# Layout of the dispatched token rows: row width, positions of the four routing fields, and the load that brings those fields back per tile

A Trainium2 kernel in raw Bass, reviewed for correctness before it was run.

## The reference

~~~python
import numpy as np
import jax
import jax.numpy as jnp
def _softmax(x, axis=-1):
    return jax.nn.softmax(x, axis=axis)
def _gelu(x):
    return jax.nn.gelu(x, approximate=True)
def _silu(x):
    return jax.nn.silu(x)
def _sigmoid(x):
    return jax.nn.sigmoid(x)
def _layernorm(x, axis=-1, eps=1e-05):
    m = jnp.mean(x, axis=axis, keepdims=True)
    v = jnp.var(x, axis=axis, keepdims=True)
    return (x - m) / jnp.sqrt(v + eps)
def _scatter_add(tgt, idx, src, axis=0):
    return tgt.at[idx].add(src)
def _segment_sum(src, seg, n):
    return jax.ops.segment_sum(src, seg, n)
kernel_name = 'mk_flamingo_gated_d1_seqx_r4_712323'
def setup_inputs(seed: int=0):
    np.random.seed(seed)
    _w = jnp.asarray
    def _rec_inputs():
        import jax
        import jax.numpy as jnp
        _rk = jax.random.key(seed)
        x = -0.000125 + 0.9999 * jax.random.normal(jax.random.fold_in(_rk, 1), (2, 1024, 256), jnp.float32)
        _lenS = 1024 - jax.random.randint(jax.random.fold_in(_rk, 7), (2,), 0, max(1, 1024 // 4) + 1, jnp.int32)
        _lenS2 = 77 - jax.random.randint(jax.random.fold_in(_rk, 8), (2,), 0, max(1, 77 // 4) + 1, jnp.int32)
        _ctx_1024P = jax.random.normal(jax.random.fold_in(_rk, 11), (2, 16, 256), jnp.float32)
        _ctx_1024c = jax.random.dirichlet(jax.random.fold_in(_rk, 511), 0.3 * jnp.ones((16,), jnp.float32), (2, 77))
        _ctx_1024t = jnp.einsum('bsk,bkd->bsd', _ctx_1024c, _ctx_1024P)
        _ctx_1024t = _ctx_1024t * jax.lax.rsqrt(jnp.mean(jnp.square(_ctx_1024t)) + 1e-12) * 0.953939
        ctx_1024 = -1.52775e-05 + 0.999936 * (_ctx_1024t + 0.3 * jax.random.normal(jax.random.fold_in(_rk, 611), (2, 77, 256), jnp.float32))
        _validS = jnp.arange(1024)[None, :] < _lenS[:, None]
        _validS2 = jnp.arange(77)[None, :] < _lenS2[:, None]
        _causal = jnp.tril(jnp.ones((1024, 1024), dtype=bool))
        mask_BxS2_bk0 = jnp.logical_not(jnp.broadcast_to(_validS2[:, :], (2, 77)))
        _g = jax.random.normal(jax.random.fold_in(_rk, 9001), (2, 1), jnp.float32)
        _g = jnp.sign(_g) * jnp.maximum(jnp.abs(_g), 1.0) + (_g == 0) * 1.0
        g_xattn = _g[0]
        g_ffn = _g[1]
        return (x, ctx_1024, mask_BxS2_bk0, g_xattn, g_ffn)
    x, ctx_1024, mask_BxS2_bk0, g_xattn, g_ffn = _rec_inputs()
    def _L0_xattn_setup():
        import jax, jax.numpy as jnp
        import numpy as np
        B, L1, L2, H = (16, 512, 512, 256)
        key = jax.random.key(seed)
        kx, ky, km, kw, kb = jax.random.split(key, 5)
        x = jax.random.normal(kx, (B, L1, H), dtype=jnp.float32)
        y = jax.random.normal(ky, (B, L2, H), dtype=jnp.float32)
        y_mask = jax.random.randint(km, (B, L2), 0, 8) == 0
        stdv = 1.0 / np.sqrt(H)
        W = jax.random.uniform(kw, (H, H), minval=-stdv, maxval=stdv, dtype=jnp.float32)
        b = jax.random.uniform(kb, (H,), minval=-stdv, maxval=stdv, dtype=jnp.float32)
        return {'x': x, 'y': y, 'y_mask': y_mask, 'W': W, 'b': b}
    _L0_xattn_all = _L0_xattn_setup()
    _L0_xattn_in = {k: v for k, v in _L0_xattn_all.items() if k in ('W', 'b')}
    del _L0_xattn_all
    def _L0_ffn_setup():
        import jax, jax.numpy as jnp
        import numpy as np
        E = 8
        TOPK = 2
        H = 256
        I = 256
        ISH = I * 2
        B, S = (2, 256)
        key = jax.random.key(seed)
        ks = jax.random.split(key, 7)
        s = 0.02
        return {'hidden_states': jax.random.normal(ks[0], (B, S, H), jnp.float32), 'w_router': jax.random.normal(ks[1], (H, E), jnp.float32) * s, 'fc1_w': jax.random.normal(ks[2], (E, H, 2 * I), jnp.float32) * s, 'fc2_w': jax.random.normal(ks[3], (E, I, H), jnp.float32) * s, 'gate_w': jax.random.normal(ks[4], (H, ISH), jnp.float32) * s, 'up_w': jax.random.normal(ks[5], (H, ISH), jnp.float32) * s, 'down_w': jax.random.normal(ks[6], (ISH, H), jnp.float32) * s}
    _L0_ffn_all = _L0_ffn_setup()
    _L0_ffn_in = {k: v for k, v in _L0_ffn_all.items() if k in ('w_router', 'fc1_w', 'fc2_w', 'gate_w', 'up_w', 'down_w')}
    del _L0_ffn_all
    return {'x': x, 'ctx_1024': ctx_1024, 'mask_BxS2_bk0': mask_BxS2_bk0, 'g_xattn': g_xattn, 'g_ffn': g_ffn, 'L0_xattn_W': _L0_xattn_in['W'], 'L0_xattn_b': _L0_xattn_in['b'], 'L0_ffn_w_router': _L0_ffn_in['w_router'], 'L0_ffn_fc1_w': _L0_ffn_in['fc1_w'], 'L0_ffn_fc2_w': _L0_ffn_in['fc2_w'], 'L0_ffn_gate_w': _L0_ffn_in['gate_w'], 'L0_ffn_up_w': _L0_ffn_in['up_w'], 'L0_ffn_down_w': _L0_ffn_in['down_w']}
def reference(x, ctx_1024, mask_BxS2_bk0, g_xattn, g_ffn, L0_xattn_W, L0_xattn_b, L0_ffn_w_router, L0_ffn_fc1_w, L0_ffn_fc2_w, L0_ffn_gate_w, L0_ffn_up_w, L0_ffn_down_w):
    import jax
    import jax.numpy as jnp
    def _L0_xattn_ref(x, y, y_mask, W, b):
        import jax, jax.numpy as jnp
        import numpy as np
        B, L1, L2, H = (16, 512, 512, 256)
        x_proj = jax.nn.relu(jnp.einsum('bih,oh->bio', x, W) + b)
        y_proj = jax.nn.relu(jnp.einsum('bjh,oh->bjo', y, W) + b)
        scores = jnp.einsum('bih,bjh->bij', x_proj, y_proj)
        scores = jnp.where(y_mask[:, None, :], -jnp.inf, scores)
        alpha = jax.nn.softmax(scores, axis=-1)
        matched_seq = jnp.einsum('bij,bjh->bih', alpha, y)
        return matched_seq
    def _L0_ffn_ref(hidden_states, w_router, fc1_w, fc2_w, gate_w, up_w, down_w):
        import jax, jax.numpy as jnp
        import numpy as np
        E = 8
        TOPK = 2
        H = 256
        I = 256
        ISH = I * 2
        B, S = (2, 256)
        orig_shape = hidden_states.shape
        x = hidden_states.reshape(-1, orig_shape[-1])
        logits = x @ w_router
        top_logits, top_idx = jax.lax.top_k(logits, TOPK)
        scores = jax.nn.softmax(top_logits, axis=-1)
        flat_idx = top_idx.reshape(-1)
        sorted_idx = jnp.argsort(flat_idx)
        permuted = x[sorted_idx // TOPK]
        eid = flat_idx[sorted_idx]
        out_perm = jnp.zeros((permuted.shape[0], orig_shape[-1]), x.dtype)
        for e in range(E):
            m = (eid == e).astype(x.dtype)[:, None]
            h1 = permuted * m @ fc1_w[e]
            proj, gate = jnp.split(h1, 2, axis=-1)
            out_perm = out_perm + jax.nn.silu(proj) * gate @ fc2_w[e]
        unperm = jnp.zeros_like(out_perm).at[sorted_idx].set(out_perm)
        moe_out = (unperm.reshape(-1, TOPK, orig_shape[-1]) * scores[:, :, None]).sum(axis=1)
        moe_out = moe_out.reshape(orig_shape)
        shared = jax.nn.silu(hidden_states @ gate_w) * (hidden_states @ up_w) @ down_w
        return moe_out + shared
    x = x + jnp.tanh(g_xattn[0]) * _L0_xattn_ref(_layernorm(x, axis=-1), ctx_1024, mask_BxS2_bk0, L0_xattn_W, L0_xattn_b)
    x = x + jnp.tanh(g_ffn[0]) * _L0_ffn_ref(_layernorm(x, axis=-1), L0_ffn_w_router, L0_ffn_fc1_w, L0_ffn_fc2_w, L0_ffn_gate_w, L0_ffn_up_w, L0_ffn_down_w)
    return x
_drawn_inputs = setup_inputs
def setup_inputs(seed=0):
    import zlib
    import numpy as np
    out = dict(_drawn_inputs(seed))
    spreads = {}
    factors = {'L0_ffn_w_router': 7.616,
     'L0_ffn_fc1_w': 6.574,
     'L0_ffn_fc2_w': 6.602,
     'L0_ffn_gate_w': 3.303,
     'L0_ffn_up_w': 3.307,
     'L0_ffn_down_w': 3.268}
    for name, (base, spread) in spreads.items():
        noise = np.random.default_rng([zlib.crc32(name.encode()), seed]).standard_normal(out[name].shape)
        drawn = base * np.exp(spread * noise) if base else spread * noise
        out[name] = jnp.asarray(drawn.astype(out[name].dtype))
    for name, factor in factors.items():
        out[name] = (out[name] * factor).astype(out[name].dtype)
    return out
~~~

## The kernel before

This version passed the check below.

Parts that the change does not touch are left out, as marked.

~~~python
import concourse.bass as bass
from concourse import mybir
from contextlib import ExitStack
F32 = mybir.dt.float32
F32R = mybir.dt.float32r
BF16 = mybir.dt.bfloat16
U16 = mybir.dt.uint16
I32 = mybir.dt.int32
U8 = mybir.dt.uint8
ALU = mybir.AluOpType
ACT = mybir.ActivationFunctionType
X = mybir.AxisListType.X
P = 128
B, S, D = 2, 1024, 256
J = 77
E, I = 8, 256
F = 512
TOK = B * S
NT = TOK // P
TB = S // P
NG = 8
GT = NT // NG
GN = GT * P
K = D // P
FC = F // P
NS = 4
SN = TOK // NS
ST = SN // P
UNITS = NS * FC
REGION = TOK + P
PAD_ROW = E * REGION
ROW = D + 4
F0, F1, F2, F3 = D // 2, D // 2 + 1, ROW - 2, ROW - 1
N_TILES = (2 * TOK + E * (P - 1)) // P
NOWHERE = 1.0e6
BIG = 1.0e30
EPS = 1e-5
SCH = 6
WCH = 3 * E
CHUNKS = SCH + WCH
SLOTS = 4
LOADS = 8
SMALL = 2 + K + K * E
NH = 2
HT = NT // NH
IN_A = 7
HELD = 2
U0 = UNITS - HELD
MID = tuple(IN_A + 2 * i for i in range(5))
LAST = tuple(range(CHUNKS - 3, CHUNKS))
LATER = {3: 1, 4: 1, 5: 1, 6: 1, 7: 1, 8: 1, 9: 2, 10: 2, 11: 2, 12: 3}
ORDER = list(range(SCH + 8)) + list(range(SCH + 12, CHUNKS)) + list(range(SCH + 8, SCH + 12))
def build(nc, x, ctx_t, ctx_in, mask, small, W_t, chunks, out):
    rows = nc.dram_tensor("rows", [PAD_ROW + P, 2 * ROW], U16).ap()
    halves = rows.rearrange("s (h c) -> (s h) c", h=2)
    parts = nc.dram_tensor("parts", [2 * TOK, D], F32).ap()
    x_v = x.rearrange("b (p t) d -> b p t d", t=TB)
    out_v = out.rearrange("b (p t) d -> b p t d", t=TB)
    parts_v = parts.rearrange("(k g p t) d -> k g p t d", k=2, g=NS, t=ST)
    with ExitStack() as ctx:
        here = [16640]
        def at_byte(name, shape, dt, byte):
            return nc.alloc_sbuf_tensor_at(name, shape, dt, offset=byte)
        def sb(name, shape, dt=F32):
            n = 1
            for d in shape[1:]:
                n *= d
            n *= 2 if dt in (BF16, U16) else 1 if dt is U8 else 4
            h = at_byte(name, shape, dt, here[0])
            here[0] += (n + 31) // 32 * 32
            return h
        def sem(name):
            return ctx.enter_context(nc.semaphore(name))
        ew_hi_at = here[0]
        ew_hi = sb("ew_hi", [P, WCH, 512], F32R)
        ew_lo_at = here[0]
        ew_lo = sb("ew_lo", [P, WCH, 512], F32R)
        sw_at = here[0]
        sw_hi = sb("sw_hi", [P, SCH, 512], F32R)
        sw_lo = sb("sw_lo", [P, SCH, 512], F32R)
        acc = sb("acc", [P, NT, D])
        hrows_at = here[0]
        hwords = sb("hwords", [P, NT + GT, 2 * ROW], U16)
        hrows = hwords[:].bitcast(F32)
        hsplit = hrows.rearrange("p i (k c) -> p i k c", k=K)
        hword = hwords[:].rearrange("p i (k c h) -> p i k c h", k=K, h=2)
        hplane = hwords[:].rearrange("p i (h c) -> p i h c", h=2)
        xt = at_byte("xt", [P, LOADS, K, P], F32, hrows_at)
        xinfo = at_byte("xinfo", [P, LOADS, 4], F32, hrows_at + LOADS * 1024)
        ht_hi_at = here[0]
        ht_hi = sb("ht_hi", [P, K, TOK], F32R)
        ht_lo_at = here[0]
        ht_lo = sb("ht_lo", [P, K, TOK], F32R)
        act = sb("act", [P, 2, 512])
        act_hi_at = here[0]
        act_hi = sb("act_hi", [P, 2, 512], F32R)
        act_lo_at = here[0]
        act_lo = sb("act_lo", [P, 2, 512], F32R)
        sw_raw = at_byte("sw_raw", [P, SCH, 512], F32, sw_at + SCH * 2048)
        ew_raw = at_byte("ew_raw", [P, WCH, 512], F32, ew_lo_at)
        a1 = ew_hi_at + 12 * 2048
        xn = [at_byte(f"xn{i}", [P, GT, D], F32, a1 + 2048 * i) for i in range(2)]
        xt_hi = [at_byte(f"xt_hi{i}", [P, K, GN], F32R, a1 + 4096 + 2048 * i) for i in range(2)]
        xt_lo = [at_byte(f"xt_lo{i}", [P, K, GN], F32R, act_lo_at + 2048 * i) for i in range(2)]
        xp = [at_byte(f"xp{i}", [P, K, GN], F32, a1 + 8192 + 2048 * i) for i in range(2)]
        wt = at_byte("wt", [P, K, D], F32, a1 + 12288)
        wt_hi = at_byte("wt_hi", [P, K, D], F32R, act_hi_at)
        wt_lo = at_byte("wt_lo", [P, K, D], F32R, act_hi_at + 2048)
        y_raw = at_byte("y_raw", [J, B, D], F32, a1 + 14336)
        y_lo = at_byte("y_lo", [J, B, D], F32R, a1 + 14336)
        y_hi = at_byte("y_hi", [J, B, D], F32R, ew_hi_at + 6 * 2048)
        yT = at_byte("yT", [P, K, B * J], F32, a1 + 16384)
        yp = at_byte("yp", [P, K, B * J], F32, a1 + 17664)
        a2 = a1 + 18944
        s_in = [at_byte(f"s_in{i}", [P, GT, J], F32, a2 + 640 * i) for i in range(2)]
        eT_hi = [at_byte(f"eT_hi{i}", [J, GN], F32R, a2 + 1280 + 1024 * i) for i in range(2)]
        eT_lo = [at_byte(f"eT_lo{i}", [J, GN], F32R, ew_hi_at + 7 * 2048 + 1024 * i) for i in range(2)]
        mbias = at_byte("mbias", [P, B, J], F32, a2 + 3328)
        mrow = at_byte("mrow", [P, B, J], U8, a2 + 3968)
        a3 = ew_hi_at + 8 * 2048
        lgx = at_byte("lgx", [P, HT, 2 * E], F32, a3)
        lg = at_byte("lg", [P, HT, E], F32, a3 + 512)
        qa = at_byte("qa", [P, HT, E], F32, a3 + 768)
        oh = at_byte("oh", [P, 2, HT, E], F32, a3 + 1024)
        place = at_byte("place", [P, HT, E], F32, a3 + 1536)
        q = at_byte("q", [P, 2, HT, E], F32, a3 + 1792)
        cmp9 = at_byte("cmp9", [P, N_TILES, E + 1], F32, a3 + 4096)
        cmp9b = at_byte("cmp9b", [P, N_TILES, E + 1], F32, a3 + 4096 + 1408)
        m_xt_hi = at_byte("m_xt_hi", [P, 2, D], F32R, ht_hi_at)
        m_xt_lo = at_byte("m_xt_lo", [P, 2, D], F32R, ht_hi_at + 2048)
        y_out = at_byte("y_out", [P, SLOTS, D], F32, ht_hi_at + 8192)
        low_buf = at_byte("low_buf", [P, NT, D], F32, ew_hi_at)
        high_buf = at_byte("high_buf", [P, NT, D], F32, ew_hi_at + 16384)
        ident = sb("ident", [P, P])
        ones = sb("ones", [P, P], BF16)
        before = sb("before", [P, P], BF16)
        sm = sb("sm", [P, SMALL])
        bcol = sm[:, 2:2 + K]
        wr_raw = sm[:, 2 + K:].rearrange("p (k e) -> p k e", e=E)
        wr = sb("wr", [P, K, 2 * E], F32R)
        tg = sb("tg", [P, 2])
        tgh = sb("tgh", [P, 2])
        half = sb("half", [P, GT * 2])
        st1 = sb("st1", [P, NT, 6])
        mv1 = sb("mv1", [P, NT, 2])
        nm1 = sb("nm1", [P, NT])
        ve1 = sb("ve1", [P, NT])
        rs1 = sb("rs1", [P, NT])
        st2 = sb("st2", [P, NT, 6])
        mv2 = sb("mv2", [P, NT, 2])
        nm2 = sb("nm2", [P, NT])
        ve2 = sb("ve2", [P, NT])
        rs2 = sb("rs2", [P, NT])
        nb2 = sb("nb2", [P, NT])
        s_max = sb("s_max", [P, NT])
        s_sum = sb("s_sum", [P, NT])
        s_inv = sb("s_inv", [P, NT])
        pick = sb("pick", [P, NT, E], BF16)
        mx = sb("mx", [P, 2, NT])
        idx = sb("idx", [P, 2, NT])
        wsm = sb("wsm", [P, 4, NT])
        slotf = sb("slotf", [P, 2, HT])
        slot = sb("slot", [P, NH, 2, HT], I32)
        e_m8 = sb("e_m8", [P, E])
        e_reg = sb("e_reg", [P, E])
        tix = sb("tix", [P, N_TILES])
        e9 = sb("e9", [P, E + 1])
        down3 = sb("down3", [P, SLOTS])
        cnt = sb("cnt", [P, E])
        cnti = sb("cnti", [P, 3, E], I32)
        cum = sb("cum", [P, 5, E])
        turns_f = sb("turns_f", [P, 2, SLOTS])
        turns_i = sb("turns_i", [P, 2, SLOTS], I32)
        turns_n = sb("turns_n", [P, 2, SLOTS], I32)
        t_exp = sb("t_exp", [P, N_TILES])
        t_expm = sb("t_expm", [P, N_TILES])
        t_w = sb("t_w", [P, N_TILES], I32)
        t_off = sb("t_off", [P, N_TILES], I32)
        t_offf = sb("t_offf", [P, N_TILES])
        dst_tmp = sb("dst_tmp", [P, N_TILES])
        dst = sb("dst", [P, N_TILES], I32)
        w_t = sb("w_t", [P, N_TILES])
        pad_rows = sb("pad_rows", [P, ROW])
        assert here[0] <= 229376, here[0]
        bank = [ctx.enter_context(nc.psum_tensor(f"bank{i}", [P, 512], F32)) for i in range(8)]
        GU = ((bank[0], bank[1]), (bank[2], bank[3]))
        BD = ((bank[4], bank[7]), (bank[5], bank[6]), (bank[4], bank[7]), (bank[5], bank[6]))
        BP = (bank[1], bank[7])
        M_H, M_Y, M_A = (bank[2], bank[3]), (bank[4], bank[7]), bank[1]
        names = """const_i const_c const_r const_m stats1 mean1 mean_first var_first rstd_first pre1 rstd1 xn_first xn_ready yp_ps yp_r tanh_g tg_half mask_b wr_h wr_l
            xt_ps xt_h xt_l wt_h wt_l y_h y_l xp_ps xp sc_ps sc_in sc_max sc_exp eT_ps eT_h eT_l mt_ps s_inv resid stats2 mean2 pre2 pow2 rstd2 h_ready h_planes
            hT_ps ht_h ht_l lg_ps lg_read rt picked rank_ps placed wts low_expert w_sign w_tanh fields slots t_expm scattered pads tb tiles_known
            chunk_h chunk_lp chunk_lv gate_ps up_ps sil prod act_h act_l dn_ps dn_added
            xT_h xT_l h1_ps m_sil m_prod aT_ps aT_h aT_l y2_ps y_sb dst_t dst_f w_f
            low_added done last_ps outs""".split()
        s = {n: sem(n) for n in names}
        x_in = [sem(f"x_in{g}") for g in range(NG)]
        small_in, wt_in, yT_in, y_in, mask_in = (sem(n) for n in ("small_in", "wt_in", "yT_in", "y_in", "mask_in"))
        chunk_in = [sem(f"chunk_in{i}") for i in range(CHUNKS // 2)]
        tile_in = [sem(f"tile_in{i}") for i in range(LOADS)]
        info_in = [sem(f"info_in{i}") for i in range(LOADS)]
        part_out = [sem(f"part_out{i}") for i in range(SLOTS)]
        low_in = [sem(f"low_in{g}") for g in range(NS)]
        high_in = [sem(f"high_in{g}") for g in range(NS)]
        def after(eng, name, value):
            if not (isinstance(value, int) and value <= 0):
                eng.wait_ge(s[name], value)
        def bc_mid(ap, n):
            return ap.unsqueeze(1).broadcast_to([ap.shape[0], n, ap.shape[1]])
        def bc_last(ap, n):
            return ap.unsqueeze(2).broadcast_to([ap.shape[0], ap.shape[1], n])
        def at(t3, i):
            return t3[:, bass.ds(i, 1), :].rearrange("p a d -> p (a d)")
        def batch_of(g):
            return g // (NG // B)
        def chunk_bufs(i):
            c = ORDER[i]
            raw_, hi_, lo_ = (sw_raw, sw_hi, sw_lo) if c < SCH else (ew_raw, ew_hi, ew_lo)
            c = c if c < SCH else c - SCH
            return raw_[:, c, :], hi_[:, c, :], lo_[:, c, :]
        def by_pool(i):
            return i < IN_A or i in MID + LAST
        def chunks_at(slot_):
            return 1 if 1 <= slot_ <= IN_A else 0
        def cut_lo(eng, i):
            after(eng, "chunk_h", i + 1)
            raw_, hi_, lo_ = chunk_bufs(i)
            eng.tensor_tensor(out=lo_, in0=raw_, in1=hi_.bitcast(F32), op=ALU.subtract)\
                .then_inc(s["chunk_lp" if by_pool(i) else "chunk_lv"], 1)
        block = ctx.enter_context(nc.Block())
        @block.sync
        def _(sp):
            def load_x(g):
                b, t = g // (NG // B), GT * (g % (NG // B))
                sp.dma_start(acc[:, GT * g:GT * g + GT, :], x_v[b, :, t:t + GT, :]).then_inc(x_in[g], 16)
            sp.dma_start(acc[0:P // 2, 0:GT, :], x_v[0, 0:P // 2, 0:GT, :]).then_inc(x_in[0], 16)
            load_x(1)
            sp.dma_start(sm[:], small).then_inc(small_in, 16)
            sp.dma_start(mrow[:], mask).then_inc(mask_in, 16)
            sp.wait_ge(x_in[0], 32)
            for g in range(2, NG):
                load_x(g)
            for i in range(0, CHUNKS, 2):
                c = ORDER[i]
                to = sw_raw[:, c:c + 2, :] if c < SCH else ew_raw[:, c - SCH:c - SCH + 2, :]
                sp.dma_start(to, chunks[c:c + 2].rearrange("c p n -> p c n")).then_inc(chunk_in[i // 2], 16)
            after(sp, "const_r", 6)
            sp.dma_start(rows[PAD_ROW:PAD_ROW + P, :], pad_rows[:].bitcast(U16)).then_inc(s["pads"], 16)
            after(sp, "tb", 2)
            for e in range(E):
                c = sp.value_load(cnti[0:1, 0, e:e + 1], min_val=0, max_val=TOK)
                sp.dma_start(rows[bass.ds(c + e * REGION, P), :], pad_rows[:].bitcast(U16)).then_inc(s["pads"], 16)
            after(sp, "pads", 16 * (E + 1))
            after(sp, "tiles_known", 3)
            off = [sp.value_load(t_off[0:1, t:t + 1], min_val=0, max_val=2 * PAD_ROW) for t in range(N_TILES)]
            after(sp, "scattered", 16 * 2 * NT)
            for t in range(N_TILES):
                i = t % LOADS
                after(sp, "xT_l", t - LOADS + 1)
                after(sp, "w_f", t - LOADS + 1)
                sp.dma_start_transpose(xt[:, i].bitcast(U16), halves[bass.ds(off[t], 2 * P), 0:D]).then_inc(tile_in[i], 16)
                sp.dma_start(xinfo[:, i, :].rearrange("p (h f) -> p h f", h=2),
                             halves[bass.ds(off[t], 2 * P), D:ROW].bitcast(F32).rearrange("(p h) f -> p h f", h=2))\
                    .then_inc(info_in[i], 16)
            for part, landed, buf in ((0, low_in, low_buf), (1, high_in, high_buf)):
                least = (TOK if part == 0 else 2 * TOK) // P // SLOTS
                n = [sp.value_load(turns_n[0:1, part, p:p + 1], min_val=16 * least, max_val=16 * N_TILES)
                     for p in range(SLOTS)]
                for p in range(SLOTS):
                    sp.wait_ge(part_out[p], n[p])
                for g in range(NS):
                    if g >= 2:
                        sp.wait_ge(landed[g - 2], 16)
                    sp.dma_start(buf[:, ST * g:ST * g + ST, :], parts_v[part, g])\
                        .then_inc(landed[g], 16)
            for g in range(NS - 1):
                after(sp, "done", g + 1)
                b, t = g // (NS // B), ST * (g % (NS // B))
                sp.dma_start(out_v[b, :, t:t + ST, :], acc[:, ST * g:ST * g + ST, :]).then_inc(s["outs"], 16)
            after(sp, "dn_added", TOK // P)
            sp.dma_start(out_v[B - 1, :, TB - 2:TB, :], acc[:, NT - 2:NT, :]).then_inc(s["outs"], 16)
            for p in range(SLOTS):
                sp.wait_ge(part_out[p], 16 * ((N_TILES + SLOTS - 1 - p) // SLOTS))
            after(sp, "outs", 16 * (NS + 1))
        @block.gpsimd
        def _(pool):
            pool.memset(ident[:], 0.0).then_inc(s["const_i"], 1)
            pool.memset(half[:], -0.5).then_inc(s["const_m"], 1)
            pool.wait_ge(s["const_i"], 1)
            pool.affine_select(out=ident[:], in_=ident[:], compare_op=ALU.not_equal, fill=1.0, base=0,
                               pattern=[[-1, P]], channel_multiplier=1).then_inc(s["const_i"], 1)
            pool.wait_ge(s["const_m"], 1)
            pre = {"1": 0, "2": 0}
            def rstd(which, sl, ve, mv, nm, rs):
                n = sl.stop - sl.start
                pool.tensor_scalar(ve[:, sl], mv[:, sl, 1], EPS, None, ALU.add).then_inc(s["pre" + which], 1)
                pool.tensor_scalar(nm[:, sl], mv[:, sl, 0], -1.0, None, ALU.mult).then_inc(s["pre" + which], 1)
                pre[which] += 2
                pool.wait_ge(s["pre" + which], pre[which])
                return pool.tensor_tensor(out=rs[:, sl], in0=ve[:, sl], in1=half[:, 0:n], op=ALU.pow)
            def rstd_first(g0, g1):
                pool.wait_ge(s["mean1"], g1)
                rstd("1", slice(GT * g0, GT * g1), ve1, mv1, nm1, rs1).then_inc(s["rstd1"], g1 - g0)
            def norm_first(g):
                after(pool, "rstd1", g + 1)
                after(pool, "xt_ps", g - 1)
                for j in range(GT):
                    i = GT * g + j
                    pool.tensor_scalar(xn[g % 2][:, j, :], acc[:, i, :], nm1[:, i:i + 1], rs1[:, i:i + 1],
                                       ALU.add, ALU.mult).then_inc(s["xn_ready"], 1)
            def rstd_second(g):
                pool.wait_ge(s["mean2"], g + 1)
                sl = slice(GT * g, GT * g + GT)
                rstd("2", sl, ve2, mv2, nm2, rs2).then_inc(s["pow2"], 1)
                pool.wait_ge(s["pow2"], g + 1)
                pool.tensor_tensor(out=nb2[:, sl], in0=nm2[:, sl], in1=rs2[:, sl], op=ALU.mult).then_inc(s["rstd2"], 1)
            after(pool, "var_first", 1)
            pool.tensor_tensor(out=rs1[:, 0:1], in0=ve1[:, 0:1], in1=half[:, 0:1], op=ALU.pow)\
                .then_inc(s["rstd_first"], 1)
            after(pool, "var_first", 2)
            pool.tensor_tensor(out=rs1[:, 1:GT], in0=ve1[:, 1:GT], in1=half[:, 1:GT], op=ALU.pow)\
                .then_inc(s["rstd1"], 1)
            rstd_first(1, 2)
            pool.memset(ones[:], 1.0).then_inc(s["const_c"], 1)
            norm_first(1)
            rstd_first(2, 3)
            def constants():
                pool.wait_ge(s["const_c"], 1)
                pool.affine_select(out=before[:], in_=ones[:], compare_op=ALU.is_gt, fill=0.0, base=0,
                                   pattern=[[1, P]], channel_multiplier=-1).then_inc(s["const_c"], 1)
                for t_, step_, n_, base_, by_row in ((e_m8, 1, E, -E, 0), (e_reg, REGION, E, 0, 0),
                                                     (tix, 1, N_TILES, 0, 0), (e9, 1, E + 1, 0, 0),
                                                     (down3, -1, SLOTS, SLOTS - 1, 0)):
                    pool.iota(t_[:], pattern=[[step_, n_]], base=base_, channel_multiplier=by_row,
                              allow_small_or_imprecise_dtypes=True).then_inc(s["const_c"], 1)
                pool.iota(hrows[:, 0:NT, F0].rearrange("p (g t) -> p g t", g=NS), pattern=[[SN, NS], [1, ST]], base=0,
                          channel_multiplier=ST, allow_small_or_imprecise_dtypes=True).then_inc(s["const_r"], 1)
                pool.memset(pad_rows[:, 0:F0], 0.0).then_inc(s["const_r"], 1)
                pool.memset(pad_rows[:, F0:F1], NOWHERE).then_inc(s["const_r"], 1)
                pool.memset(pad_rows[:, F1:ROW], 0.0).then_inc(s["const_r"], 3)
            def weight_fields(h):
                sl = slice(HT * h, HT * h + HT)
                after(pool, "tg_half", 2)
                after(pool, "w_tanh", h + 1)
                pool.tensor_scalar(hrows[:, sl, F2], wsm[:, 3, sl], tgh[:, 0:1], tgh[:, 0:1], ALU.mult, ALU.add)\
                    .then_inc(s["fields"], 1)
                pool.tensor_scalar(hrows[:, sl, F3], wsm[:, 3, sl], tgh[:, 1:2], None, ALU.mult)\
                    .then_inc(s["fields"], 1)
            def scatter(h, n0, n1):
                if n0 == 0:
                    after(pool, "fields", 2 * (h + 1))
                    after(pool, "low_expert", h + 1)
                    after(pool, "const_r", 6)
                    after(pool, "slots", h + 1)
                for n in range(n0, n1):
                    k, i = n % 2, n // 2
                    after(pool, "h_planes", 2 * ((HT * h + i) // GT + 1))
                    pool.indirect_dma_start(
                        out=rows, out_offset=bass.IndirectOffsetOnAxis(ap=slot[:, h, k, i:i + 1], axis=0),
                        in_=hwords[:, HT * h + i, :], in_offset=None, bounds_check=PAD_ROW - 1, oob_is_err=False,
                    ).then_inc(s["scattered"], 16)
            done = 0
            for t in range(NG):
                if t + 2 < NG:
                    norm_first(t + 2)
                if 0 <= t - 2:
                    rstd_second(t - 2)
                if t + 3 < NG:
                    rstd_first(t + 3, t + 4)
                if t == 0:
                    constants()
                for i in range(done, done + chunks_at(t - 1)):
                    cut_lo(pool, i)
                done += chunks_at(t - 1)
            for i in range(done, IN_A):
                cut_lo(pool, i)
            weight_fields(0)
            scatter(0, 0, 1)
            rstd_second(NG - 2)
            scatter(0, 1, 3)
            rstd_second(NG - 1)
            scatter(0, 3, 8)
            cut_lo(pool, MID[0])
            scatter(0, 8, 12)
            cut_lo(pool, MID[1])
            scatter(0, 12, 2 * HT)
            cut_lo(pool, MID[2])
            weight_fields(1)
            scatter(1, 0, 6)
            cut_lo(pool, MID[3])
            scatter(1, 6, 11)
            cut_lo(pool, MID[4])
            scatter(1, 11, 2 * HT)
            for i in LAST:
                cut_lo(pool, i)
            for t in range(N_TILES):
                after(pool, "dst_f", t + 1)
                after(pool, "y_sb", t + 1)
                pool.indirect_dma_start(
                    out=parts, out_offset=bass.IndirectOffsetOnAxis(ap=dst[:, t:t + 1], axis=0),
                    in_=y_out[:, t % SLOTS, :], in_offset=None, bounds_check=2 * TOK - 1, oob_is_err=False,
                ).then_inc(part_out[t % SLOTS], 16)
        @block.scalar
        def _(a):
            a.dma_start(acc[P // 2:P, 0:GT, :], x_v[0, P // 2:P, 0:GT, :]).then_inc(x_in[0], 16)
            a.dma_start(wt[:], W_t).then_inc(wt_in, 16)
            a.dma_start(yT[:], ctx_t).then_inc(yT_in, 16)
            a.dma_start(y_raw[:], ctx_in).then_inc(y_in, 16)
            def hi(out_, in_, name):
                return a.activation(out_, in_, ACT.Identity).then_inc(s[name], 1)
            def cut_hi(i):
                a.wait_ge(chunk_in[i // 2], 16)
                if i == IN_A:
                    after(a, "mt_ps", NG)
                if i == CHUNKS - 4:
                    after(a, "tiles_known", 3)
                hi(chunk_bufs(i)[1], chunk_bufs(i)[0], "chunk_h")
            a.wait_ge(small_in, 16)
            a.activation(tg[:], sm[:, 0:2], ACT.Tanh).then_inc(s["tanh_g"], 1)
            hi(wr[:, :, 0:E], wr_raw, "wr_h")
            a.wait_ge(wt_in, 16)
            hi(wt_hi[:], wt[:], "wt_h")
            def cut_context():
                a.wait_ge(y_in, 16)
                after(a, "tanh_g", 1)
                a.activation(y_hi[:], y_raw[:], ACT.Identity, scale=tg[0:J, 0:1]).then_inc(s["y_h"], 1)
            def context_relu():
                after(a, "yp_ps", 1)
                for o in range(K):
                    a.activation(yp[:, o, :], bank[5][:, o * B * J:(o + 1) * B * J], ACT.Relu, bias=bcol[:, o:o + 1])\
                        .then_inc(s["yp_r"], 1)
            def copy_xt(g):
                after(a, "xt_ps", g + 1)
                after(a, "xp_ps", K * (g - 1))
                hi(xt_hi[g % 2][:].rearrange("p k n -> p (k n)"), bank[0][:], "xt_h")
            def project_relu(g):
                after(a, "sc_ps", g - 1)
                for o in range(K):
                    after(a, "xp_ps", K * g + o + 1)
                    a.activation(xp[g % 2][:, o, :], BP[o][:, 0:GN], ACT.Relu, bias=bcol[:, o:o + 1])\
                        .then_inc(s["xp"], 1)
            def softmax_exp(g):
                after(a, "sc_max", g + 1)
                for j in range(GT):
                    i = GT * g + j
                    a.activation(s_in[g % 2][:, j, :], s_in[g % 2][:, j, :], ACT.Exp, bias=s_max[:, i:i + 1],
                                 accum_out=s_sum[:, i:i + 1]).then_inc(s["sc_exp"], 1)
            def copy_eT(g):
                after(a, "eT_ps", g + 1)
                after(a, "mt_ps", g - 1)
                hi(eT_hi[g % 2][:], bank[3][0:J, 0:GN], "eT_h")
            def norm_second(g):
                after(a, "rstd2", g + 1)
                for j in range(GT):
                    i = GT * g + j
                    a.activation(hsplit[:, i + GT, :, 0:P], acc[:, i, :].rearrange("p (k c) -> p k c", k=K), ACT.Identity, bias=nb2[:, i:i + 1],
                                 scale=rs2[:, i:i + 1]).then_inc(s["h_ready"], 1)
            def planes(g):
                after(a, "h_ready", GT * (g + 1))
                after(a, "hT_ps", g)
                after(a, "h_planes", 2 * g)
                i = GT * g
                for h in range(2):
# ... lines 464 to 587 left out
        def _(v):
            TT, TS, STT = v.tensor_tensor, v.tensor_scalar, v.scalar_tensor_tensor
# ... lines 590 to 711 left out
            def weigh(h):
# ... lines 713 to 715 left out
                TT(wsm[:, 1, sl], mx[:, 0, sl], mx[:, 1, sl], ALU.subtract).then_inc(s["wts"], 1)
                TT(hrows[:, sl, F1], idx[:, 0, sl], idx[:, 1, sl], ALU.min).then_inc(s["low_expert"], 1)
                after(v, "wts", 3 * h + 2)
                STT(out=wsm[:, 2, sl], in0=wsm[:, 0, sl], scalar=-0.5, in1=wsm[:, 1, sl], op0=ALU.add, op1=ALU.mult)\
# ... lines 720 to 848 left out
            def m_dst(t):
                i = t % LOADS
                v.wait_ge(info_in[i], 16 * (t // LOADS + 1))
                after(v, "t_expm", 1)
                TS(dst_tmp[:, t:t + 1], xinfo[:, i, 1:2], t_expm[:, t:t + 1], float(TOK),
                   ALU.not_equal, ALU.mult).then_inc(s["dst_t"], 1)
                after(v, "dst_t", t + 1)
                TT(dst[:, t:t + 1], dst_tmp[:, t:t + 1], xinfo[:, i, 0:1], ALU.add).then_inc(s["dst_f"], 1)
                STT(out=w_t[:, t:t + 1], in0=dst_tmp[:, t:t + 1], scalar=xinfo[:, i, 3:4],
                    in1=xinfo[:, i, 2:3], op0=ALU.mult, op1=ALU.add).then_inc(s["w_f"], 1)
            def m_prod(t, p):
                after(v, "m_sil", t + 1)
# ... lines 861 to 909 left out
        def _(pe):
# ... lines 911 to 1141 left out
            def expert_of(t):
                return nc.values_load(t_w[0:1, bass.ds(t, 1)], engines=(mybir.EngineType.PE,), min_val=0,
                                      max_val=E - 1, skip_runtime_bounds_check_because="t_w is held to 0..E-1")
            def weights(e, c, lo_, hi_):
# ... lines 1146 to 1198 left out
def kernel(**inputs):
# ... lines 1200 to 1224 left out
    args = [nc.dram_tensor(name, a.shape, _mybir.dt.from_np(a.dtype), kind="ExternalInput").ap()
            for name, a in arrays.items()]
    args.append(nc.dram_tensor("out_0", (2, 1024, 256), _mybir.dt.float32, kind="ExternalOutput").ap())
# ... lines 1228 to 1231 left out
~~~

## The change

Each dispatched row carries 256 normalised values, split into two 16-bit planes, plus four fields: token index, low expert and two weight terms. The change widens the row from 260 to 264 words and puts all four fields side by side behind the first plane. The per-tile field load then becomes one contiguous 16-byte run per token instead of two 8-byte runs. This halves the number of small descriptors on the load path of the expert tiles.

~~~diff
--- before.py
+++ after.py
@@ -28,10 +28,10 @@
 ST = SN // P
 UNITS = NS * FC
 REGION = TOK + P
 PAD_ROW = E * REGION
-ROW = D + 4
-F0, F1, F2, F3 = D // 2, D // 2 + 1, ROW - 2, ROW - 1
+ROW = D + 8
+F0, F1, F2, F3 = (D // 2 + i for i in range(4))
 N_TILES = (2 * TOK + E * (P - 1)) // P
 NOWHERE = 1.0e6
 BIG = 1.0e30
 EPS = 1e-5
@@ -258,10 +258,10 @@
                 i = t % LOADS
                 after(sp, "xT_l", t - LOADS + 1)
                 after(sp, "w_f", t - LOADS + 1)
                 sp.dma_start_transpose(xt[:, i].bitcast(U16), halves[bass.ds(off[t], 2 * P), 0:D]).then_inc(tile_in[i], 16)
-                sp.dma_start(xinfo[:, i, :].rearrange("p (h f) -> p h f", h=2),
-                             halves[bass.ds(off[t], 2 * P), D:ROW].bitcast(F32).rearrange("(p h) f -> p h f", h=2))\
+                sp.dma_start(xinfo[:, i, :], halves[bass.ds(off[t], 2 * P), D:ROW].bitcast(F32)
+                             .rearrange("(p h) f -> p h f", h=2)[:, 0, :])\
                     .then_inc(info_in[i], 16)
             for part, landed, buf in ((0, low_in, low_buf), (1, high_in, high_buf)):
                 least = (TOK if part == 0 else 2 * TOK) // P // SLOTS
                 n = [sp.value_load(turns_n[0:1, part, p:p + 1], min_val=16 * least, max_val=16 * N_TILES)
~~~

## The check

The check is the build for the chip, then a run in the instruction-level simulator with its race detector on. The run must end, and the outputs must be finite and agree with the reference within bounds. The ways it can end:

A. it passes
B. a data race: two accesses to the same memory (SBUF, PSUM or DRAM) that nothing orders, a PSUM bank conflict among them
C. a semaphore race: a wait that different increments can meet, or an increment or clear that is not ordered with a wait and can change what the wait sees
D. deadlock or hang: instructions wait on each other for ever, whether the build finds the cycle, the simulator stops, or the run times out
E. NaN or inf turns up in an output or on the way
F. wrong values: finite, but they differ from the reference by more than the check allows
G. a read of memory that was never written or still holds another tile's data, or an access out of bounds
H. the build refuses the kernel: no space, an operand or instruction that the hardware rules do not allow, or a check of the builder such as low-precision accumulation
I. the chip stops the program with an error

## The review, before the run

**Layout.** `ROW` is now 264, so `halves` has a pitch of 264 uint16, or 132 words.
- Plane 0 takes words 0..127, the fields take 128..131, and plane 1 takes 132..259. Words 260..263 are spare.
- `hsplit`, `hword` and `hplane` all derive their pitch from `ROW`. The visible writer `hsplit[:, i + GT, :, 0:P]` therefore touches 0..127 and 132..259 and misses the fields.
- The omitted `planes` body must already slice to 128 and 256. The old half was 130 words wide, so an unsliced use could not have worked.

**Field load.**
- `D:ROW` is 8 uint16, which bitcasts to 4 words. `"(p h) f -> p h f"` gives [128, 2, 4], and `[:, 0, :]` keeps the first half-row of each token.
- This is correct only if the offset in half-rows is even. The range `max_val=2 * PAD_ROW` and the old two-half read both depend on that already.
- The byte address is `off * 528 + 512`, a multiple of 4.
- Fields land in order F0..F3. `m_dst` reads 0:1 as token, 1:2 as low expert, 2:3 as F2 and 3:4 as F3, so the meaning is unchanged.
- The last reachable half-row is 2·17408 + 256, exactly the end of `halves`.

**Transpose load.** It still reads `0:D` of 256 half-rows, now at a 528-byte pitch. The destination `xt` does not move.

**Pads.** The three memsets cover 0:128, 128:129 and 129:264, so every word of `pad_rows` is written. `const_r` still totals 1+1+1+3 = 6, the value both consumers wait for.

**Space.**
- `hwords` grows from 18720 to 19008 bytes. `pad_rows` rounds to 1056 bytes in both versions.
- Summing the allocations from 16640 gives 226688 bytes before and 226976 after, below the asserted 229376.
- All later offsets move by 288, a multiple of 32.

**Aliasing.** `xt` and `xinfo` cover 8320 bytes from `hrows_at`.
- At a 1056-byte pitch this is still rows 0..7.
- Their first write follows `after(sp, "scattered", 16 * 2 * NT)`, so every scatter has finished reading.
- Scatters wait on `h_planes`. `planes(g)` waits for `hT_ps` of the previous group, which covers the PE reads of those rows.

**Ordering of fields.**
- F2 and F3 are Pool writes counted by `fields`, two per half. The scatter waits for `2 * (h + 1)`.
- F1 is covered by `low_expert` and F0 by `const_r`.
- The new words 130 and 131 lie in the gap between the planes, so no ScalarE plane write or PE read overlaps them.
- F1 (VectorE) and F2 (Pool) are now adjacent words but share no byte.

**Semaphores.** `info_in` still gets one DMA of 16 per tile. Slot reuse is still held by `after(sp, "w_f", t - LOADS + 1)`. No count changes.

**Least trusted place: the spare words.**
- No visible code writes words 260..263 of `hwords` rows 0..15. The scatter sends `in_=hwords[:, HT * h + i, :]`, the whole 528 uint16, so it copies eight never-written uint16 per token into `rows`. The old layout had no such gap.
- These words are not consumed afterwards. The transpose reads uint16 0..255 of each half, and the field load reads 256..263 of half 0 only. The spare words are 256..263 of half 1.
- The scatter's tensors are uint16, so the filler passes as integers and no arithmetic sees it as a float. It could fail only if the simulator refused an integer copy of unwritten SBUF outright.

**Build.** The new source AP has fewer dimensions than before, [128, 4] against [128, 2, 2]. The added integer index contributes offset zero to an already dynamic AP. The scatter row is 1056 bytes on both sides.

**Numerics.** No value or operation order changes.

Chances: A 81, B 2, C 1, D 1, E 4, F 3, G 6, H 2, I 0.

Forecast: A

## The result

The version read memory that it had not written, or went out of bounds.

~~~text
RuntimeError: Attempt to read data for sbuf tensor hwords_54 (id: 11) accessed memory that's partially uninitialized
~~~

## The repair

A later version passed the same check. Against the failing version:

~~~diff
--- before.py
+++ after.py
@@ -238,19 +238,19 @@
             sp.dma_start(sm[:], small).then_inc(small_in, 16)
             sp.dma_start(mrow[:], mask).then_inc(mask_in, 16)
             sp.wait_ge(x_in[0], 32)
             for g in range(2, NG):
                 load_x(g)
             for i in range(0, CHUNKS, 2):
                 c = ORDER[i]
                 to = sw_raw[:, c:c + 2, :] if c < SCH else ew_raw[:, c - SCH:c - SCH + 2, :]
                 sp.dma_start(to, chunks[c:c + 2].rearrange("c p n -> p c n")).then_inc(chunk_in[i // 2], 16)
-            after(sp, "const_r", 6)
+            after(sp, "const_r", 7)
             sp.dma_start(rows[PAD_ROW:PAD_ROW + P, :], pad_rows[:].bitcast(U16)).then_inc(s["pads"], 16)
             after(sp, "tb", 2)
             for e in range(E):
                 c = sp.value_load(cnti[0:1, 0, e:e + 1], min_val=0, max_val=TOK)
                 sp.dma_start(rows[bass.ds(c + e * REGION, P), :], pad_rows[:].bitcast(U16)).then_inc(s["pads"], 16)
             after(sp, "pads", 16 * (E + 1))
             after(sp, "tiles_known", 3)
             off = [sp.value_load(t_off[0:1, t:t + 1], min_val=0, max_val=2 * PAD_ROW) for t in range(N_TILES)]
             after(sp, "scattered", 16 * 2 * NT)
@@ -329,34 +329,35 @@
                 pool.affine_select(out=before[:], in_=ones[:], compare_op=ALU.is_gt, fill=0.0, base=0,
                                    pattern=[[1, P]], channel_multiplier=-1).then_inc(s["const_c"], 1)
                 for t_, step_, n_, base_, by_row in ((e_m8, 1, E, -E, 0), (e_reg, REGION, E, 0, 0),
                                                      (tix, 1, N_TILES, 0, 0), (e9, 1, E + 1, 0, 0),
                                                      (down3, -1, SLOTS, SLOTS - 1, 0)):
                     pool.iota(t_[:], pattern=[[step_, n_]], base=base_, channel_multiplier=by_row,
                               allow_small_or_imprecise_dtypes=True).then_inc(s["const_c"], 1)
                 pool.iota(hrows[:, 0:NT, F0].rearrange("p (g t) -> p g t", g=NS), pattern=[[SN, NS], [1, ST]], base=0,
                           channel_multiplier=ST, allow_small_or_imprecise_dtypes=True).then_inc(s["const_r"], 1)
+                pool.memset(hrows[:, 0:NT, ROW - 4:ROW], 0.0).then_inc(s["const_r"], 1)
                 pool.memset(pad_rows[:, 0:F0], 0.0).then_inc(s["const_r"], 1)
                 pool.memset(pad_rows[:, F0:F1], NOWHERE).then_inc(s["const_r"], 1)
                 pool.memset(pad_rows[:, F1:ROW], 0.0).then_inc(s["const_r"], 3)
             def weight_fields(h):
                 sl = slice(HT * h, HT * h + HT)
                 after(pool, "tg_half", 2)
                 after(pool, "w_tanh", h + 1)
                 pool.tensor_scalar(hrows[:, sl, F2], wsm[:, 3, sl], tgh[:, 0:1], tgh[:, 0:1], ALU.mult, ALU.add)\
                     .then_inc(s["fields"], 1)
                 pool.tensor_scalar(hrows[:, sl, F3], wsm[:, 3, sl], tgh[:, 1:2], None, ALU.mult)\
                     .then_inc(s["fields"], 1)
             def scatter(h, n0, n1):
                 if n0 == 0:
                     after(pool, "fields", 2 * (h + 1))
                     after(pool, "low_expert", h + 1)
-                    after(pool, "const_r", 6)
+                    after(pool, "const_r", 7)
                     after(pool, "slots", h + 1)
                 for n in range(n0, n1):
                     k, i = n % 2, n // 2
                     after(pool, "h_planes", 2 * ((HT * h + i) // GT + 1))
                     pool.indirect_dma_start(
                         out=rows, out_offset=bass.IndirectOffsetOnAxis(ap=slot[:, h, k, i:i + 1], axis=0),
                         in_=hwords[:, HT * h + i, :], in_offset=None, bounds_check=PAD_ROW - 1, oob_is_err=False,
                     ).then_inc(s["scattered"], 16)
             done = 0
~~~

## Which parts matter

Each of these was run through the same check:

- only the part of the repair at lines 247 to 247 (from `after(sp, "const_r", 6)`) of the failing version: read memory that it had not written, or went out of bounds, as before
- only the part of the repair at lines 338 to 338 (from `pool.memset(pad_rows[:, 0:F0], 0.0).then_inc(s["const_r"], 1)`) of the failing version: passed the check
- only the part of the repair at lines 353 to 353 (from `after(pool, "const_r", 6)`) of the failing version: deadlocked ("DeadlockException: Deadlock detected! / simulate(): machine quiescent with 14 timeline(s) still parked — deadlock: /   core 0 I-1447: parked on SemWait { wait: SyncWait { sync_type: semaphore, id: 102, ant_name: Some("const_r"), wait_mode: sem_ge_imm, wait_value: Some(7), wait_reg: None }, receive_overhead_ns: 8 }")

## Why

**Fault.** The lines are `ROW = D + 8` together with `F0, F1, F2, F3 = (D // 2 + i for i in range(4))`. A row of `hrows` is now 264 float32 words, split by `hsplit` into K = 2 halves of 132 words.

- `hsplit[:, i + GT, :, 0:P]` writes words 0..127 and 132..259 of rows 2..17. The body of `planes`, which by its name and its semaphore fills the scattered rows 0..15, is left out; the same two ranges are assumed for it.
- The four fields fill words 128..131.
- That makes 260 words. Words 260..263, which are uint16 520..527, have no writer in the code shown.

The earlier layout had no gap. Its halves were 130 words wide: plane 0 in 0..127, F0 and F1 in 128..129, plane 1 in 130..257, F2 and F3 in 258..259. All 260 words were written.

**How the message arises.** The scatter reads whole rows: `in_=hwords[:, HT * h + i, :]` takes 528 uint16 per partition, of which 520 were written and 8 were not. This matches "sbuf tensor hwords_54" and "partially uninitialized". All 32 scatters have this shape. In code order the first is `scatter(0, 0, 1)`, which reads row 0.

The message names the tensor but not the instruction. Two runs of parts narrow it down. Without the new memset, `const_r` totals 1+1+1+3 = 6.

- With only SP's wait raised to 7, SP can never pass it, so none of the pad, transpose or field DMAs after it can start. The read of unwritten memory still happened.
- With only Pool's wait in `scatter` raised to 7, the read did not happen and the run deadlocked instead.

The read therefore lies behind Pool's wait and not behind SP's, which points to the scatter.

**The deadlock run.** In Pool's stream `constants()` comes first and `scatter` later. Both the waiter (`after(pool, "const_r", 7)`) and the only source of increments (`constants()`) are on Pool. The increments had all been made and came to 6, so this is a missing count and not a cycle. It belongs to that partial edit and says nothing about the failing version's ordering.

**Repair.** The effective line is `pool.memset(hrows[:, 0:NT, ROW - 4:ROW], 0.0).then_inc(s["const_r"], 1)`. It writes words 260..263 of rows 0..15, exactly the rows that are scattered. Alone it passed the check. It gives the bytes a defined value before the scatter reads them, so the read is made legitimate and not hidden from the checker.

The two waits raised from 6 to 7 do not cure the fault. With the memset the increments run 1, 2, 3, 4, 7 in code order, because the last memset carries 3. If they land in that order, a wait for 6 is met only by that last increment, so it already covers the new memset. Raising the waits to 7 makes them equal the total and removes the reliance on that order, but the run shows that the check does not require it. Without the memset neither raised wait can be satisfied.

**Not settled.** The message does not say which scatter stopped the run. Lines 464 to 587 and other ranges are left out, so the absence of another writer of words 260..263 is inferred from the visible writers and from the memset curing the error. Whether the outputs would have been right with undefined filler was not run.

## On a chip

Going by the code shown, only the checker objects: the scatter would copy stray SBUF bytes into half 1, uint16 256..263, of each row of `rows` that it writes. The transpose load reads `0:D` of each half, and the field load takes `D:ROW` of half 0 only, so neither load reads them. This rests on the code; nothing was run on a chip.

## The review in hindsight

The review named the cause but chose another letter. Under "Least trusted place" it found words 260..263, counted "eight never-written uint16 per token", and noted that the old layout had no gap. It then forecast A, with 6 for G.

The step that went wrong is: "The scatter's tensors are uint16, so the filler passes as integers and no arithmetic sees it as a float." It assumed without checking that unwritten memory matters only once a value reaches float arithmetic. The simulator's refusal was raised on the read of the tensor itself, so neither the dtype nor the absence of a later consumer helped. The review stated the condition, "if the simulator refused an integer copy of unwritten SBUF outright", and treated it as unlikely.

The code gave the count before any run: 520 uint16 written per row against 528 in `in_=hwords[:, HT * h + i, :]`. It also gave a contrast that the review had already worked out. `pool.memset(pad_rows[:, F1:ROW], 0.0)` stretches with `ROW` and covers the filler of the pad rows, while no visible line does the same for `hwords`.

## What to carry to other kernels

When a change widens a row or moves fields inside it, count the elements written per row against the elements that each whole-row copy reads, and find a writer for every spare word. A copy counts as a read: here a uint16 DMA of filler that no shown load consumes was still refused. When filler initialisation adds an increment to a semaphore, change the increments and the wait values together, since raising Pool's wait alone hung here.
